# A change to a kernel

A Trainium2 kernel in raw Bass. Each change is traced through the code before it is run; then its result is given, and at the end why.

## The inputs

From the reference program:

~~~python
kernel_name = 'mk_decoder_postln_d2_seqx_r8_98fb0b'
~~~

The reference program's inputs, by name, type and shape:

~~~text
x: float32 [8, 128, 512]
ctx_4096: float32 [8, 128, 512]
mask_1x1xSxS2_ff0: float32 [1, 1, 128, 128]
L0_attn_w_down: float32 [128, 512]
L0_attn_b_down: float32 [128]
L0_attn_w_up: float32 [512, 128]
L0_attn_b_up: float32 [512]
L0_attn_gate1: float32 []
L0_attn_hy_in_w: float32 [552, 128]
L0_attn_hy_conv_w: float32 [288, 1, 7]
L0_attn_hy_conv_b: float32 [288]
L0_attn_hy_dt_bias: float32 [4]
L0_attn_hy_A_log: float32 [4]
L0_attn_hy_D: float32 [4]
L0_attn_hy_fcD_w: float32 [4, 256]
L0_attn_hy_norm_w: float32 [256]
L0_attn_hy_out_w: float32 [128, 256]
L0_xattn_Wq: float32 [1536, 512]
L0_xattn_Wk: float32 [384, 512]
L0_xattn_Wv: float32 [384, 512]
L0_xattn_Wo: float32 [512, 1536]
L0_ffn_gate_w: int32 [512, 1792]
L0_ffn_gate_z: int32 [4, 1792]
L0_ffn_gate_s: float32 [4, 1792]
L0_ffn_up_w: int32 [512, 1792]
L0_ffn_up_z: int32 [4, 1792]
L0_ffn_up_s: float32 [4, 1792]
L0_ffn_down_w: int32 [1792, 512]
L0_ffn_down_z: int32 [14, 512]
L0_ffn_down_s: float32 [14, 512]
L1_attn_w_qkv: float32 [1536, 512]
L1_attn_b_qkv: float32 [1536]
L1_attn_w_out: float32 [512, 512]
L1_attn_b_out: float32 [512]
L1_xattn_Wq: float32 [4096, 512]
L1_xattn_Wk: float32 [1024, 512]
L1_xattn_Wv: float32 [1024, 512]
L1_xattn_Wo: float32 [512, 4096]
L1_xattn_q_norm_w: float32 [128]
L1_xattn_k_norm_w: float32 [128]
L1_ffn_W: float32 [512, 512]
L1_ffn_b: float32 [512]
L1_ffn_A: float32 [8, 16, 512]
L1_ffn_B: float32 [8, 512, 16]
L1_ffn_router_W: float32 [8, 512]
L1_ffn_router_b: float32 [8]
~~~

## The kernel

This version passes the check below. Parts that the changes do not touch are left out, as marked.

~~~python
import math
from contextlib import ExitStack
import numpy as np
import concourse.bass as bass
from concourse import mybir
from concourse.alu_op_type import AluOpType as ALU
FP32 = mybir.dt.float32
F32R = mybir.dt.float32r
INT32 = mybir.dt.int32
ACT = mybir.ActivationFunctionType
AX = mybir.AxisListType.X
P = 128
B, S, D = 8, 128, 512
KC = D // P
TOK = B * S
HALF = 512
LN_EPS = 1e-5
def bc(ap, axis, shape):
    return ap.unsqueeze(axis).to_broadcast(shape)
def raw(ap):
    return ap.bitcast(FP32)
class Memory:
    def __init__(self, sb):
        self.xtok = sb("xtok", [P, B, D])
        self.xT_hi = sb("xT_hi", [P, KC, TOK], F32R)
        self.xT_lo = sb("xT_lo", [P, KC, TOK], F32R)
        self.cT_hi = sb("cT_hi", [P, KC, TOK], F32R)
        self.cT_lo = sb("cT_lo", [P, KC, TOK], F32R)
        self.ident, self.ones = sb("ident", [P, P]), sb("ones", [P, P])
        self.minus_half = sb("minus_half", [P, 32])
        self.stats, self.meanvar = sb("stats", [P, B, 6]), sb("meanvar", [P, B, 2])
        self.var, self.rstd = sb("var", [P, B]), sb("rstd", [P, B])
        self.norm_bank = None
# ... lines 34 to 42 left out
def three(pe, out, a_hi, a_lo, b_hi, b_lo, first, last):
    pe.matmul(out, a_hi, b_hi, start=first, stop=False)
    pe.matmul(out, a_lo, b_hi, start=False, stop=False)
    return pe.matmul(out, a_hi, b_lo, start=False, stop=last)
# ... lines 47 to 49 left out
def norm_vector(dve, m, s, transposed=True):
# ... lines 51 to 56 left out
    dve.tensor_scalar(m.var[:, :], m.meanvar[:, :, 1], LN_EPS, None, ALU.add).then_inc(s["var"], 1)
# ... lines 58 to 67 left out
def norm_gpsimd(pool, m, s):
    pool.wait_ge(s["var"], 1)
    pool.tensor_tensor(m.rstd[:, :], m.var[:, :], m.minus_half[:, 0:B], ALU.pow).then_inc(s["rstd"], 1)
def norm_tensor(pe, m, s):
    for b in range(B):
        pe.wait_ge(s["x"], b + 1)
        if b >= 2:
            pe.wait_ge(s["lo"], b - 1)
        for c in range(KC):
            last = pe.transpose(m.norm_bank[b % 2][:, c * P:(c + 1) * P], m.xtok[:, b, c * P:(c + 1) * P], m.ident[:, :])
        last.then_inc(s["turned"], 1)
def norm_scalar(act, m, s):
    for b in range(B):
        act.wait_ge(s["turned"], b + 1)
        act.activation(m.xT_hi[:, :, b * P:(b + 1) * P], m.norm_bank[b % 2][:, :].rearrange("p (c n) -> p c n", c=KC),
                       ACT.Copy).then_inc(s["hi"], 1)
DM, DIN, DST, NH, HDIM, TAPS = 128, 256, 16, 4, 64, 7
# ... lines 85 to 93 left out
        def sb(name, shape, dt=FP32):
            return ctx.enter_context(nc.sbuf_tensor("hy_" + name, shape, dt))
        def pb(name, n=HALF):
            return ctx.enter_context(nc.psum_tensor("hy_" + name, [P, n], FP32))
# ... lines 98 to 122 left out
        sp = [sb(f"sp{i}", [P, L * 2 * NH]) for i in range(6)]
# ... lines 124 to 137 left out
        bank = [pb(f"bank{i}") for i in range(6)]
        skip_bank = pb("skip_bank", L * NH)
        m.norm_bank = bank[2:4]
# ... lines 141 to 392 left out
class Attention:
    Q = 4
# ... lines 395 to 397 left out
        self.KEYS = key_tiles * P
# ... lines 399 to 403 left out
        self.LAG = 2
# ... lines 405 to 407 left out
def attention_stage(nc, m, io, sem, a):
    wq, wk, wv, wo = (io[w] for w in a.weights)
    G, HD, KT, T, KEYS, NQ, PARTS, U, CH, LAG, Q = a.G, a.HD, a.KT, a.T, a.KEYS, a.NH, a.PARTS, a.U, a.CH, a.LAG, a.Q
    KCH, QS = a.KCH, a.QS
    KW = 2 * HD if a.normed else HD
    scale = 1.0 / math.sqrt(HD)
    with ExitStack() as ctx:
        def sb(name, shape, dt=FP32):
            return ctx.enter_context(nc.sbuf_tensor(f"{a.tag}_{name}", shape, dt))
        def pb(name):
            return ctx.enter_context(nc.psum_tensor(f"{a.tag}_{name}", [P, HALF], FP32))
        raw_w = sb("raw_w", [P, Q * D])
        raw_q, raw_o = raw_w[:, 0:KC * Q * HD].rearrange("p (c n) -> p c n", c=KC), raw_w[0:HD, :].rearrange("p (h n) -> p h n", h=Q)
        q_hi, q_lo = (sb(n, [P, KC, Q * HD], F32R) for n in ("q_hi", "q_lo"))
        raw_kv, kv_hi, kv_lo = (sb(n, [P, KC, KW], dt) for n, dt in (("raw_kv", FP32), ("kv_hi", F32R), ("kv_lo", F32R)))
        o_hi, o_lo = (sb(n, [HD, Q, D], F32R) for n in ("o_hi", "o_lo"))
        qT = sb("qT", [HD, Q, TOK])
        if a.normed:
            kv = sb("kv", [P, T, 2 * HD])
# ... lines 427 to 430 left out
        kT = sb("kT", [HD, T, P])
        prob = sb("prob", [P, 3, NQ, KEYS])
        prT = sb("prT", [P, 2, NQ * KT, P])
        peak = sb("peak", [P, 3, NQ])
        total = sb("total", [P, 3, NQ])
        inv = sb("inv", [P, 3, NQ])
# ... lines 437 to 447 left out
        score = [pb(f"score{i}") for i in range(2)]
        turn = pb("turn")
        mixed = [pb(f"mixed{i}") for i in range(2)]
        rows = pb("rows")
        proj = [pb(f"proj{i}") for i in range(2)]
        m.norm_bank = proj
# ... lines 454 to 461 left out
        with nc.Block() as block:
# ... lines 463 to 468 left out
                def load(g):
                    sp.wait_ge(s["split_kv"], chunks * g)
                    for n, w in ((0, wk), (1, wv))[0:KW // HD]:
                        sp.dma_start(raw_kv[:, :, n * HD:(n + 1) * HD],
                                     w.rearrange("(c p) n -> p c n", p=P)[:, :, bass.ds(g * HD, HD)]).then_inc(s["ld_kv"], 16)
                    sp.wait_ge(s["split_o"], chunks * g)
                    sp.dma_start(raw_q[:, :, :], wq.rearrange("(c p) n -> p c n", p=P)[:, :, bass.ds(g * Q * HD, Q * HD)]).then_inc(s["ld_q"], 16)
                    sp.wait_ge(s["split_q"], chunks * (g + 1))
                    sp.dma_start(raw_o[:, :, :], wo.rearrange("(g h d) n -> g d h n", h=Q, d=HD)[bass.ds(g, 1), :, :, :]
                                 .rearrange("a d h n -> (a d) h n")).then_inc(s["ld_o"], 16)
# ... lines 479 to 486 left out
                def split(w, hi, lo, n, done, turn, high=s["split_hi"]):
                    one = bc(m.ones[0:w.shape[0], 0:1], 2, [w.shape[0], 1, w.shape[2]])
                    pool.tensor_tensor(hi[:, n:n + 1, :], w[:, n:n + 1, :], one, ALU.mult).then_inc(high, 1)
                    pool.wait_ge(high, turn + 1)
                    pool.tensor_tensor(lo[:, n:n + 1, :], w[:, n:n + 1, :], raw(hi[:, n:n + 1, :]), ALU.subtract).then_inc(done, 1)
# ... lines 492 to 569 left out
                    def scores(u):
                        b, h0 = u // PARTS, (u % PARTS) * NQ
                        if u >= 2:
                            pe.wait_ge(s["masked"] if a.normed else s["exp"], U * g + u - 1)
                        for h in range(NQ):
                            last = pe.matmul(score[u % 2][:, h * KEYS:(h + 1) * KEYS], qT[:, h0 + h, b * P:(b + 1) * P],
                                             kT[:, b * KT:(b + 1) * KT, :].rearrange("p t n -> p (t n)"), start=True, stop=True)
                        last.then_inc(s["score"], 1)
# ... lines 578 to 614 left out
                    def out_rows(b):
                        pe.wait_ge(s["out_lo"], U * g + PARTS * (b + 1))
                        pe.wait_ge(s["add"], B * g + b)
                        for h in range(Q):
                            last = three(pe, rows[:, :], out_hi[:, b % 2, h, :], out_lo[:, b % 2, h, :], o_hi[:, h, :], o_lo[:, h, :],
                                         h == 0, h == Q - 1)
                        last.then_inc(s["rows"], 1)
# ... lines 622 to 665 left out
            def _(act):
                def group(g):
# ... lines 668 to 683 left out
                    for j in range(2 * Q):
# ... lines 685 to 687 left out
                        if a.normed and j in a.TURN:
                            i = a.TURN.index(j)
                            act.wait_ge(s["k_turn"], 2 * g + i + 1)
                            act.activation(kT[:, 4 * i:4 * i + 4, :].rearrange("p t n -> p (t n)"), turn[0:HD, :], ACT.Copy,
                                           scale=nw2[:, :]).then_inc(s["kT"], 1)
# ... lines 693 to 716 left out
            def _(dve):
                def peaks(g, u):
                    b = u // PARTS
                    dve.wait_ge(s["score"], U * g + u + 1)
                    if a.normed:
# ... lines 722 to 729 left out
                        src = prob[:, u % 3, :, :]
                    else:
                        src = score[u % 2][:, :].rearrange("p (h n) -> p h n", h=NQ)
                    dve.tensor_reduce(peak[:, u % 3, :], src, AX, ALU.max, negate=True).then_inc(s["peak"], 1)
# ... lines 734 to 780 left out
                    dve.tensor_tensor(m.xtok[:, b, :], m.xtok[:, b, :], rows[:, :], ALU.add).then_inc(s["add"], 1)
# ... lines 782 to 789 left out
def context_stage(nc, m, io, sem):
    with ExitStack() as ctx:
        cT = ctx.enter_context(nc.sbuf_tensor("cT", [P, KC, TOK], FP32))
        ld, hi, lo = sem("c_ld"), sem("c_hi"), sem("c_lo")
# ... lines 794 to 809 left out
MT = 2
TURNS = INNER // (MT * P)
WIDE = MT * P
def ffn0_stage(nc, m, io, sem):
    with ExitStack() as ctx:
        def sb(name, shape, dt=FP32):
            return ctx.enter_context(nc.sbuf_tensor("ff_" + name, shape, dt))
        def pb(name):
            return ctx.enter_context(nc.psum_tensor("ff_" + name, [P, HALF], FP32))
# ... lines 819 to 829 left out
        rows = [pb(f"rows{i}") for i in range(2)]
        m.norm_bank = gate
# ... lines 832 to 836 left out
        with nc.Block() as block:
            @block.sync
            def _(sp):
                def load(g):
                    sp.wait_ge(s["sub_gu"], g)
                    sp.wait_ge(s["w_gu"], g)
                    cols = bass.ds(g * WIDE, WIDE)
# ... lines 844 to 858 left out
            def _(pool):
                def scale(g):
# ... lines 861 to 864 left out
                def low(g):
# ... lines 866 to 876 left out
            def _(pe):
                def group(g):
                    pe.wait_ge(s["lo_gu"], g + 1)
                    for j in range(CHAINS):
                        half, k = j // MT, j % MT
                        cols = slice(half * HALF, (half + 1) * HALF)
# ... lines 883 to 901 left out
            def _(act):
                def group(g):
                    for j in range(CHAINS + 1):
# ... lines 905 to 907 left out
                        if j:
                            n = j - 1
                            half, k = n // MT, n % MT
# ... lines 911 to 918 left out
            def _(dve):
                def subtract(g):
                    dve.wait_ge(s["ld_gu"], 96 * (g + 1))
                    dve.wait_ge(s["lo_gu"], g)
                    dve.tensor_tensor(gu_w[:, :, :, :], gu_q[:, :, :, :], gu_z[:, :, :, :], ALU.subtract).then_inc(s["sub_gu"], 1)
                    dve.wait_ge(s["ld_dn"], 48 * (g + 1))
                    dve.wait_ge(s["lo_dn"], g)
                    dve.tensor_tensor(dn_w[:, :, :], dn_q[:, :, :], dn_z[:, :, :], ALU.subtract).then_inc(s["sub_dn"], 1)
# ... lines 927 to 930 left out
                def high_dn(g):
                    dve.wait_ge(s["w_dn"], g + 1)
                    dve.wait_ge(s["rows"], B * g)
                    dve.tensor_copy(dn_hi[:, :, :], dn_w[:, :, :]).then_inc(s["hi_dn"], 1)
                def group(g, last):
                    for j in range(CHAINS + 1):
# ... lines 937 to 941 left out
                        if j:
                            n = j - 1
                            half, k = n // MT, n % MT
                            dve.wait_ge(s["h_hi"], CHAINS * g + n + 1)
                            dve.tensor_tensor(h_lo[:, k, half * HALF:(half + 1) * HALF], h[:, n % 2, :],
                                              raw(h_hi[:, k, half * HALF:(half + 1) * HALF]), ALU.subtract).then_inc(s["h_lo"], 1)
                        if j == 1 and not last:
                            subtract(g + 1)
                    if not last:
                        high_gu(g + 1)
                    for b in range(B):
                        dve.wait_ge(s["rows"], B * g + b + 1)
                        dve.wait_ge(s["add"], B * g + b)
                        dve.tensor_tensor(m.xtok[:, b, :], m.xtok[:, b, :], rows[b % 2][:, :], ALU.add).then_inc(s["add"], 1)
                    if not last:
                        high_dn(g + 1)
                subtract(0)
                high_gu(0)
                high_dn(0)
                group(0, False)
                with dve.Fori(1, TURNS - 1) as g:
                    group(g, False)
                group(TURNS - 1, True)
                dve.wait_ge(s["add"], B * TURNS)
                norm_vector(dve, m, n2)
AH = 32
# ... lines 968 to 1195 stand in the diff
def lora_stage(nc, m, io, sem):
    with ExitStack() as ctx:
        def sb(name, shape, dt=FP32):
            return ctx.enter_context(nc.sbuf_tensor("lo_" + name, shape, dt))
        def pb(name):
            return ctx.enter_context(nc.psum_tensor("lo_" + name, [P, HALF], FP32))
        WA = D + P
        w_raw, w_hi, w_lo = (sb(n, [P, KC, WA], dt) for n, dt in (("w_raw", FP32), ("w_hi", F32R), ("w_lo", F32R)))
        b_raw, b_hi, b_lo = (sb(n, [P, D], dt) for n, dt in (("b_raw", FP32), ("b_hi", F32R), ("b_lo", F32R)))
        bias = sb("bias", [P, D])
        r_w = sb("r_w", [P, KC, E_])
        r_b = sb("r_b", [B, E_])
        q_hi, q_lo, q = (sb(n, [P, KC, B]) for n in ("q_hi", "q_lo", "q"))
        lg, pr, wide = sb("lg", [B, E_]), sb("pr", [B, E_]), sb("wide", [B, E_, R_])
        pk, tot, inv = (sb(n, [B, 1]) for n in ("pk", "tot", "inv"))
        route = sb("route", [P, B])
        t = sb("t", [P, B, S])
        t_hi, t_lo = (sb(n, [P, B, S], F32R) for n in ("t_hi", "t_lo"))
        low = [pb(f"low{i}") for i in range(2)]
        rows = [pb(f"rows{i}") for i in range(2)]
        small = pb("small")
        s = {n: sem("lo_" + n) for n in (
            "ld_w", "ld_s", "hi", "lo", "chain", "q", "logits", "lg", "exp", "wide", "route", "low", "t_hi",
            "t_lo", "res", "rows", "add", "stored")}
        n5 = norm_sems(sem, "n5")
        with nc.Block() as block:
            @block.sync
            def _(sp):
                sp.dma_start(r_w[:, :, :], io["r_wT"].rearrange("(c p) n -> p c n", p=P)).then_inc(s["ld_s"], 16)
                sp.dma_start(r_b[:, :], io["r_b"].partition_broadcast(B)).then_inc(s["ld_s"], 16)
                sp.dma_start(bias[:, :], io["f_b"].partition_broadcast(P)).then_inc(s["ld_s"], 16)
                sp.dma_start(w_raw[:, :, D:WA], io["f_aT"].rearrange("(c p) n -> p c n", p=P)).then_inc(s["ld_w"], 16)
                sp.dma_start(w_raw[:, :, 0:D], io["f_wT"].rearrange("(c p) n -> p c n", p=P)).then_inc(s["ld_w"], 16)
                sp.dma_start(b_raw[:, :], io["f_bT"]).then_inc(s["ld_w"], 16)
                for b in range(B):
                    sp.wait_ge(n5["x"], b + 1)
                    sp.dma_start(io["out"][b, :, :], m.xtok[:, b, :]).then_inc(s["stored"], 16)
                sp.wait_ge(s["stored"], 16 * B)
            @block.gpsimd
            def _(pool):
                pool.wait_ge(s["ld_w"], 48)
                pool.wait_ge(s["hi"], 2)
                pool.tensor_tensor(w_lo[:, :, :], w_raw[:, :, :], raw(w_hi[:, :, :]), ALU.subtract).then_inc(s["lo"], 1)
                pool.tensor_tensor(b_lo[:, :], b_raw[:, :], raw(b_hi[:, :]), ALU.subtract).then_inc(s["lo"], 1)
# ... lines 1240 to 1277 left out
                dve.tensor_copy(w_hi[:, :, :], w_raw[:, :, :]).then_inc(s["hi"], 1)
                dve.tensor_copy(b_hi[:, :], b_raw[:, :]).then_inc(s["hi"], 1)
# ... lines 1280 to 1296 left out
                dve.tensor_tensor(m.xtok[:, :, :], m.xtok[:, :, :], bc(bias[:, :], 1, [P, B, D]), ALU.add).then_inc(s["res"], 1)
# ... lines 1298 to 1300 left out
                    dve.tensor_tensor(m.xtok[:, b, :], m.xtok[:, b, :], rows[b % 2][:, :], ALU.add).then_inc(s["add"], 1)
# ... lines 1302 to 1306 left out
        def sb(name, shape, dt=FP32):
            return ctx.enter_context(nc.sbuf_tensor(name, shape, dt))
# ... lines 1309 to 1319 left out
    return np.repeat(np.eye(HC, dtype=np.float32), AD, axis=0)
def alibi_bias():
    slopes = np.float32(1.0) / np.power(np.float32(2.0), np.arange(1, AH + 1, dtype=np.float32) * np.float32(8 / AH))
    bias = slopes[:, None] * np.arange(1 - S, 1, dtype=np.float32)[None, :]
# ... lines 1324 to 1349 left out
    arrays, io = {}, {}
# ... lines 1351 to 1353 left out
        io[name] = tensor
# ... lines 1355 to 1358 left out
~~~

## The check

Each version is built for the chip and then run in the instruction-level simulator with its race detector on. The run must end, and the outputs must be finite and agree with the reference within bounds. A version can fail by a data race, a semaphore race, a deadlock, NaN or inf, wrong values, a read of memory that it has not written, or a refusal by the build. The simulator fills memory that was never written with NaN and refuses most reads of bytes that still belong to an earlier tile.

## Change 1, to the kernel above

~~~diff
--- before.py
+++ after.py
@@ -968,228 +968,353 @@
 AD = D // AH
 HC = P // AD
 AC = AH // HC
-AUG = AD + 1
+def batch_stats(dve, m, s, b):
+    dve.bn_stats(m.stats[:, b, :], m.xtok[:, b, :]).then_inc(s["stats"], 1)
+    dve.wait_ge(s["stats"], b + 1)
+    dve.bn_aggr(m.meanvar[:, b, :], m.stats[:, b, :]).then_inc(s["aggr"], 1)
+    dve.wait_ge(s["aggr"], b + 1)
+    dve.tensor_scalar(m.var[:, b:b + 1], m.meanvar[:, b, 1:2], LN_EPS, None, ALU.add).then_inc(s["var"], 1)
+def batch_rstd(pool, m, s, b):
+    pool.wait_ge(s["var"], b + 1)
+    pool.tensor_tensor(m.rstd[:, b:b + 1], m.var[:, b:b + 1], m.minus_half[:, 0:1], ALU.pow).then_inc(s["rstd"], 1)
+def batch_scale(dve, m, s, b):
+    dve.wait_ge(s["rstd"], b + 1)
+    dve.tensor_scalar(m.xtok[:, b, :], m.xtok[:, b, :], m.meanvar[:, b, 0:1], m.rstd[:, b:b + 1],
+                      ALU.subtract, ALU.mult).then_inc(s["x"], 1)
+def batch_turn(pe, m, s, b, bank):
+    pe.wait_ge(s["x"], b + 1)
+    for c in range(KC):
+        last = pe.transpose(bank[:, c * P:(c + 1) * P], m.xtok[:, b, c * P:(c + 1) * P], m.ident[:, :])
+    last.then_inc(s["turned"], 1)
+def batch_high(act, m, s, b, bank):
+    act.wait_ge(s["turned"], b + 1)
+    act.activation(m.xT_hi[:, :, b * P:(b + 1) * P], bank.rearrange("p (c n) -> p c n", c=KC), ACT.Copy).then_inc(s["hi"], 1)
+def batch_low(dve, m, s, b, bank):
+    dve.wait_ge(s["hi"], b + 1)
+    dve.tensor_tensor(m.xT_lo[:, :, b * P:(b + 1) * P], bank.rearrange("p (c n) -> p c n", c=KC),
+                      raw(m.xT_hi[:, :, b * P:(b + 1) * P]), ALU.subtract).then_inc(s["lo"], 1)
 def self_stage(nc, m, io, sem):
+    UNITS = B * AC
+    PAIR = 2 * P
+    ROW = 32
+    PADDED = AH * ROW
+    STEPS = 4 * (B - 1) + 11
+    SMALL = 3 * AC + 2
     with ExitStack() as ctx:
         def sb(name, shape, dt=FP32):
             return ctx.enter_context(nc.sbuf_tensor("sa_" + name, shape, dt))
         def pb(name, n=HALF):
             return ctx.enter_context(nc.psum_tensor("sa_" + name, [P, n], FP32))
-        w_raw, w_hi, w_lo = (sb(n, [P, KC, 2 * P], dt) for n, dt in (("w_raw", FP32), ("w_hi", F32R), ("w_lo", F32R)))
-        o_raw, o_hi, o_lo = (sb(n, [P, KC, D], dt) for n, dt in (("o_raw", FP32), ("o_hi", F32R), ("o_lo", F32R)))
-        bias_qk = sb("bias_qk", [P, 2])
-        bias_v = sb("bias_v", [P, D])
+        w_hi, w_lo = m.cT_hi, m.cT_lo
+        wv_hi, wv_lo, wo_hi, wo_lo = (sb(n, [P, KC, D], F32R) for n in ("wv_hi", "wv_lo", "wo_hi", "wo_lo"))
+        work = sb("work", [P, 3 * KC * D])
+        raw_q, raw_k, raw_v = (work[:, n * KC * D:(n + 1) * KC * D].rearrange("p (c n) -> p c n", c=KC) for n in range(3))
+        prob = work[:, 0:3 * HC * S].rearrange("p (a h n) -> p a h n", a=3, h=HC)
+        prT = work[:, 3 * HC * S:5 * HC * S].rearrange("p (a h n) -> p a h n", a=2, h=HC)
+        KEYS = AC * 2 * PAIR
+        kv = sb("kv", [P, 2, KEYS + 2 * PADDED])
+        k_own = kv[:, :, 0:KEYS].rearrange("p a (c n s) -> p a c n s", c=AC, n=2)
+        v_pad = kv[:, :, KEYS:KEYS + 2 * PADDED].rearrange("p a (i x) -> p a i x", i=2)
+        raw_o = kv[:, 1, 0:KC * D].rearrange("p (c n) -> p c n", c=KC)
+        raw_c = kv[:, 0, :].rearrange("p (c n) -> p c n", c=KC)
+        qT = sb("qT", [P, 2, AC, PAIR])
+        alibi = sb("alibi", [P, AC, HC, S])
+        oT_hi, oT_lo = (sb(n, [P, 2, AC, P], F32R) for n in ("oT_hi", "oT_lo"))
+        own, par = sb("own", [P, HC]), sb("par", [P, 2])
+        bias = sb("bias", [P, 3, AC])
+        kb = sb("kb", [P, AC, 2])
         bias_o = sb("bias_o", [P, D])
-        own = sb("own", [P, HC])
-        alibi = sb("alibi", [P, HC, S])
-        qT, kT = sb("qT", [P, TOK]), sb("kT", [P, TOK])
-        k_own = sb("k_own", [P, 2, HC, S])
-        v = sb("v", [P, B, AH, AUG])
-        prob = sb("prob", [P, 3, HC, S])
-        prT = sb("prT", [P, HC, S])
-        peak = sb("peak", [P, 3, HC])
-        inv = sb("inv", [P, HC])
-        o_tok = sb("o_tok", [P, 2, HC, AD])
-        oT_hi, oT_lo = (sb(n, [P, KC, TOK], F32R) for n in ("oT_hi", "oT_lo"))
-        score = [pb(f"score{i}", HC * S) for i in range(2)]
+        peak, total, inv = (sb(n, [P, 3, HC]) for n in ("peak", "total", "inv"))
+        score = pb("score", 4 * HALF)
+        score4 = score[:, :].rearrange("p (j n) -> p j n", j=4)
         turn = pb("turn", HC * S)
         pv = pb("pv")
-        back = pb("back")
-        proj = [turn[:, 0:HALF], turn[:, HALF:2 * HALF]]
-        m.norm_bank = proj
+        proj = pb("proj")
         s = {n: sem("sa_" + n) for n in (
-            "ld_w", "ld_qk", "ld_v", "ld_o", "ld_own", "ld_alibi", "split_hi", "split", "o_hi", "o_lo",
-            "ld_wv", "wv_hi", "wv_lo", "ones", "v_proj", "proj", "v", "qk", "k_own", "score", "masked", "peak", "exp", "turn", "prT", "pv", "inv",
-            "o_tok", "back", "oT_hi", "oT_lo", "res", "rows", "add")}
+            "ld_q", "ld_k", "ld_v", "ld_o", "ld_small", "ld_alibi", "ld_c", "q_hi", "q_lo", "k_hi", "k_lo", "v_hi", "v_lo",
+            "o_hi", "o_lo", "par", "kb", "zeros", "res", "proj", "q", "qk", "vt", "score", "masked", "peak", "exp_a", "sub",
+            "exp_b", "tot", "inv", "norm", "turn", "prT", "pv", "oT_hi", "oT_lo", "rows", "add", "c_hi", "c_lo")}
         n3 = norm_sems(sem, "n3")
-        LAG = 2
-        PROJ = 4
+        def pair_qk(pe, p, c, q_out, k_out):
+            cols = slice(p * PAIR, (p + 1) * PAIR)
+            for n, out in ((0, q_out), (1, k_out)):
+                if out is None:
+                    continue
+                for k in range(KC):
+                    f = slice(n * D + c * P, n * D + (c + 1) * P)
+                    last = three(pe, out, w_hi[:, k, f], w_lo[:, k, f], m.xT_hi[:, k, cols], m.xT_lo[:, k, cols], k == 0, k == KC - 1)
+            return last
+        def batch_v(pe, b, out):
+            for k in range(KC):
+                last = three(pe, out, m.xT_hi[:, k, b * P:(b + 1) * P], m.xT_lo[:, k, b * P:(b + 1) * P],
+                             wv_hi[:, k, :], wv_lo[:, k, :], k == 0, k == KC - 1)
+            return last
+        def evac_k(act, p, c, src):
+            for n in range(2):
+                last = act.activation(k_own[:, p % 2, c, n, :], src, ACT.Identity, bias=kb[:, c, n:n + 1], scale=par[:, n:n + 1])
+            last.then_inc(s["qk"], 1)
+        def evac_q(act, p, c, src):
+            return act.activation(qT[:, p % 2, c, :], src, ACT.Identity, bias=bias[:, 0, c:c + 1])
+        def evac_v(act, b, src):
+            heads = src.rearrange("p (a n d) -> p a n d", n=2, d=AD)
+            blocks = v_pad[:, b // 2 % 2, b % 2, :].rearrange("p (a x) -> p a x", x=2 * ROW)
+            act.activation(blocks[:, :, 0:AD], heads[:, :, 0, :], ACT.Copy)
+            act.activation(blocks[:, :, 2 * ROW - AD:2 * ROW], heads[:, :, 1, :], ACT.Copy).then_inc(s["vt"], 1)
         with nc.Block() as block:
             @block.sync
             def _(sp):
-                sp.dma_start(own[:, :], io["own"]).then_inc(s["ld_own"], 16)
-                sp.dma_start(o_raw[:, :, :], io["w_qkvT"].rearrange("(c p) n -> p c n", p=P)[:, :, 2 * D:3 * D]).then_inc(s["ld_wv"], 16)
-                sp.dma_start(bias_v[:, :], io["b_qkv"][2 * D:3 * D].partition_broadcast(P)).then_inc(s["ld_v"], 16)
-                sp.dma_start(bias_o[:, :], io["b_out"].partition_broadcast(P)).then_inc(s["ld_o"], 16)
-                def load(c):
-                    sp.wait_ge(s["split"], c)
-                    for n in range(2):
-                        sp.dma_start(w_raw[:, :, n * P:(n + 1) * P],
-                                     io["w_qkvT"].rearrange("(c p) n -> p c n", p=P)[:, :, bass.ds(c * P + n * D, P)]).then_inc(s["ld_w"], 16)
-                    sp.wait_ge(s["qk"], 4 * c)
-                    for n in range(2):
-                        sp.dma_start(bias_qk[:, n:n + 1], io["b_qkv"][bass.ds(c * P + n * D, P)].rearrange("(p a) -> p a", a=1)).then_inc(s["ld_qk"], 16)
-                    sp.wait_ge(s["masked"], B * c)
-                    sp.dma_start(alibi[:, :, :], io["alibi"].rearrange("(c h) q k -> c q h k", h=HC)[bass.ds(c, 1), :, :, :]
-                                 .rearrange("a q h k -> (a q) h k")).then_inc(s["ld_alibi"], 16)
-                load(0)
-                sp.wait_ge(s["wv_lo"], 1)
-                sp.dma_start(o_raw[:, :, :], io["w_oT"].rearrange("(c p) n -> p c n", p=P)).then_inc(s["ld_o"], 16)
-                with sp.Fori(1, AC) as c:
-                    load(c)
+                cols = io["w_qkvT"].rearrange("(c p) n -> p c n", p=P)
+                sp.dma_start(raw_q, cols[:, :, 0:D]).then_inc(s["ld_q"], 16)
+                sp.dma_start(raw_k, cols[:, :, D:2 * D]).then_inc(s["ld_k"], 16)
+                sp.dma_start(raw_v, cols[:, :, 2 * D:3 * D]).then_inc(s["ld_v"], 16)
+                for c in range(AC):
+                    sp.dma_start(alibi[:, c, :, :], io["alibi"].rearrange("(c h) q k -> c q h k", h=HC)[c, :, :, :]).then_inc(s["ld_alibi"], 16)
+                sp.dma_start(raw_o, io["w_oT"].rearrange("(c p) n -> p c n", p=P)).then_inc(s["ld_o"], 16)
+                ctxT = io["ctxT"].rearrange("(c p) n -> p c n", p=P)
+                sp.wait_ge(s["score"], UNITS - 2 * AC)
+                sp.dma_start(raw_c[:, 0:2, :], ctxT[:, 0:2, :]).then_inc(s["ld_c"], 16)
+                sp.wait_ge(s["pv"], UNITS - 2 * AC)
+                sp.dma_start(raw_c[:, 2:4, :], ctxT[:, 2:4, :]).then_inc(s["ld_c"], 16)
             @block.gpsimd
             def _(pool):
-                def split(c):
-                    pool.wait_ge(s["ld_w"], 32 * (c + 1))
-                    pool.wait_ge(s["proj"], PROJ * c)
-                    pool.tensor_tensor(w_hi[:, :, :], w_raw[:, :, :], bc(m.ones[:, 0:1], 2, [P, KC, 2 * P]), ALU.mult).then_inc(s["split_hi"], 1)
-                    pool.wait_ge(s["split_hi"], c + 1)
-                    pool.tensor_tensor(w_lo[:, :, :], w_raw[:, :, :], raw(w_hi[:, :, :]), ALU.subtract).then_inc(s["split"], 1)
-                def chunk(c, last):
-                    for b in range(B):
-                        if b == 0:
-                            pool.wait_ge(s["qk"], 4 * c + 2)
-                        pool.wait_ge(s["score"], B * c + max(b - 1, 0))
-                        pool.tensor_tensor(k_own[:, b % 2, :, :], bc(kT[:, b * P:(b + 1) * P], 1, [P, HC, S]),
-                                           bc(own[:, :], 2, [P, HC, S]), ALU.mult).then_inc(s["k_own"], 1)
-                        if b == 3 and not last:
-                            split(c + 1)
-                pool.memset(v[:, :, :, :], 1.0).then_inc(s["ones"], 1)
-                split(0)
-                pool.wait_ge(s["ld_own"], 16)
-                chunk(0, False)
-                with pool.Fori(1, AC - 1) as c:
-                    chunk(c, False)
-                chunk(AC - 1, True)
-                norm_gpsimd(pool, m, n3)
+                zeros = kv[:, :, KEYS:KEYS + 2 * PADDED].rearrange("p a (y x) -> p a y x", x=2 * ROW)
+                for a in range(2):
+                    pool.memset(zeros[:, a, :, AD:2 * ROW - AD], 0.0).then_inc(s["zeros"], 1)
+                pool.wait_ge(s["k_hi"], 1)
+                pool.tensor_tensor(w_lo[:, :, D:2 * D], raw_k, raw(w_hi[:, :, D:2 * D]), ALU.subtract).then_inc(s["k_lo"], 1)
+                pool.wait_ge(s["o_hi"], 1)
+                pool.tensor_tensor(wo_lo[:, :, :], raw_o, raw(wo_hi[:, :, :]), ALU.subtract).then_inc(s["o_lo"], 1)
+                pool.wait_ge(s["ld_small"], 16 * SMALL)
+                for b in range(B):
+                    pool.tensor_tensor(m.xtok[:, b, :], m.xtok[:, b, :], bias_o[:, :], ALU.add).then_inc(s["res"], 1)
+                for t in range(STEPS):
+                    if t >= 9 and (t - 9) % 4 == 0:
+                        batch_rstd(pool, m, n3, (t - 9) // 4)
+                    u = t - 1
+                    if 0 <= u < UNITS:
+                        pool.wait_ge(s["inv"], u + 1)
+                        pool.tensor_tensor(prob[:, u % 3, :, :], prob[:, u % 3, :, :], bc(inv[:, u % 3, :], 2, [P, HC, S]), ALU.mult).then_inc(s["norm"], 1)
+                    if t < UNITS:
+                        half = prob[:, t % 3, HC // 2:HC, :]
+                        pool.wait_ge(s["peak"], t + 1)
+                        pool.tensor_tensor(half, half, bc(peak[:, t % 3, HC // 2:HC], 2, [P, HC // 2, S]), ALU.add).then_inc(s["sub"], 1)
+                    if UNITS - 4 <= t < UNITS:
+                        k = t - (UNITS - 4)
+                        pool.wait_ge(s["c_hi"], k + 1)
+                        pool.tensor_tensor(m.cT_lo[:, k, :], raw_c[:, k, :], raw(m.cT_hi[:, k, :]), ALU.subtract).then_inc(s["c_lo"], 1)
             @block.tensor
             def _(pe):
-                def chunk(c):
-                    pe.wait_ge(s["split"], c + 1)
-                    for j in range(PROJ):
-                        if j >= 2:
-                            pe.wait_ge(s["qk"], 4 * c + j - 1)
-                        n, half = 1 - j // 2, j % 2
-                        cols = slice(half * HALF, (half + 1) * HALF)
-                        for k in range(KC):
-                            last = three(pe, proj[j % 2], w_hi[:, k, n * P:(n + 1) * P], w_lo[:, k, n * P:(n + 1) * P],
-                                         m.xT_hi[:, k, cols], m.xT_lo[:, k, cols], k == 0, k == KC - 1)
-                        last.then_inc(s["proj"], 1)
-                    for b in range(B + LAG + 1):
-                        u = b - LAG
-                        if 0 <= u < B:
-                            pe.wait_ge(s["exp"], B * c + u + 1)
-                            for n in range(HC):
-                                last = pe.transpose(turn[:, n * P:(n + 1) * P], prob[:, u % 3, n, :], m.ident[:, :])
-                            last.then_inc(s["turn"], 1)
-                        if b < B:
-                            pe.wait_ge(s["k_own"], B * c + b + 1)
-                            if b == 0:
-                                pe.wait_ge(s["qk"], 4 * (c + 1))
-                            if b >= 2:
-                                pe.wait_ge(s["masked"], B * c + b - 1)
-                            for n in range(2):
-                                last = pe.matmul(score[b % 2][:, n * HALF:(n + 1) * HALF], qT[:, b * P:(b + 1) * P],
-                                                 k_own[:, b % 2, :, :].rearrange("p h n -> p (h n)")[:, n * HALF:(n + 1) * HALF],
-                                                 start=True, stop=True)
-                            last.then_inc(s["score"], 1)
-                        if u >= 1:
-                            pe.wait_ge(s["o_tok"], B * c + u)
-                            pe.wait_ge(s["oT_lo"], B * c + u - 1)
-                            pe.transpose(back[:, 0:P], o_tok[:, (u - 1) % 2, :, :].rearrange("p h d -> p (h d)"), m.ident[:, :]).then_inc(s["back"], 1)
-                        if 0 <= u < B:
-                            pe.wait_ge(s["prT"], B * c + u + 1)
-                            for n in range(HC):
-                                last = pe.matmul(pv[:, n * AUG:(n + 1) * AUG], prT[:, n, :], v[:, u, bass.ds(c * HC + n, 1), :].rearrange("p a d -> p (a d)"),
-                                                 start=True, stop=True)
-                            last.then_inc(s["pv"], 1)
-                pe.wait_ge(s["wv_lo"], 1)
-                for t in range(B):
-                    if t >= 2:
-                        pe.wait_ge(s["v"], t - 1)
-                    for k in range(KC):
-                        last = three(pe, proj[t % 2], m.xT_hi[:, k, t * P:(t + 1) * P], m.xT_lo[:, k, t * P:(t + 1) * P],
-                                     o_hi[:, k, :], o_lo[:, k, :], k == 0, k == KC - 1)
-                    last.then_inc(s["v_proj"], 1)
-                pe.wait_ge(s["v"], B)
-                chunk(0)
-                with pe.Fori(1, AC) as c:
-                    chunk(c)
-                pe.wait_ge(s["oT_lo"], AC * B)
-                pe.wait_ge(s["o_lo"], 1)
-                for b in range(B):
-                    if b >= 2:
-                        pe.wait_ge(s["add"], b - 1)
-                    for k in range(KC):
-                        last = three(pe, score[b % 2][:, 0:HALF], oT_hi[:, k, b * P:(b + 1) * P], oT_lo[:, k, b * P:(b + 1) * P],
-                                     o_hi[:, k, :], o_lo[:, k, :], k == 0, k == KC - 1)
+                def scores(u):
+                    b, c = u // AC, u % AC
+                    p, i = b // 2, b % 2
+                    pe.wait_ge(s["qk"], 4 * p + c + 1)
+                    if u >= 2:
+                        pe.wait_ge(s["masked"], u - 1)
+                    for j in range(4):
+                        rows = slice(ROW * j, ROW * (j + 1))
+                        bank = score[:, j * HALF + (u % 2) * PAIR:j * HALF + (u % 2 + 1) * PAIR]
+                        last = pe.matmul(bank.rearrange("p (n k) -> p n k", n=2),
+                                         qT[rows, p % 2, c, i * P:(i + 1) * P],
+                                         k_own[rows, p % 2, c, :, i * P:(i + 1) * P], start=True, stop=True)
+                    last.then_inc(s["score"], 1)
+                def turned(u):
+                    pe.wait_ge(s["norm"], u + 1)
+                    if u:
+                        pe.wait_ge(s["prT"], u)
+                    for h in range(HC):
+                        last = pe.transpose(turn[:, h * P:(h + 1) * P], prob[:, u % 3, h, :], m.ident[:, :])
+                    last.then_inc(s["turn"], 1)
+                def values(u):
+                    b, c = u // AC, u % AC
+                    pe.wait_ge(s["prT"], u + 1)
+                    pe.wait_ge(s["vt"], b + 1)
+                    if u >= 4:
+                        pe.wait_ge(s["oT_lo"], u - 3)
+                    for n in range(2):
+                        for j in range(4):
+                            h = c * HC + 2 * j + n
+                            last = pe.matmul(pv[ROW * j:ROW * (j + 1), (u % 4) * P:(u % 4 + 1) * P],
+                                             v_pad[:, b // 2 % 2, b % 2, h * ROW:(h + 1) * ROW],
+                                             prT[:, u % 2, 2 * j + n, :], start=n == 0, stop=n == 1)
+                    last.then_inc(s["pv"], 1)
+                def out_rows(b):
+                    pe.wait_ge(s["oT_lo"], AC * (b + 1))
+                    pe.wait_ge(s["o_lo"], 1)
+                    for c in range(AC):
+                        last = three(pe, proj[:, :], oT_hi[:, b % 2, c, :], oT_lo[:, b % 2, c, :], wo_hi[:, c, :], wo_lo[:, c, :],
+                                     c == 0, c == AC - 1)
                     last.then_inc(s["rows"], 1)
-                norm_tensor(pe, m, n3)
+                pe.wait_ge(s["q_lo"], 1)
+                for c in range(AC):
+                    pair_qk(pe, 0, c, score[:, c * HALF:c * HALF + PAIR], None).then_inc(s["proj"], 1)
+                pe.wait_ge(s["k_lo"], 1)
+                for c in range(AC):
+                    pair_qk(pe, 0, c, None, score[:, c * HALF + PAIR:(c + 1) * HALF]).then_inc(s["proj"], 1)
+                pe.wait_ge(s["v_lo"], 1)
+                for i in range(2):
+                    batch_v(pe, i, turn[:, i * HALF:(i + 1) * HALF]).then_inc(s["proj"], 1)
+                pe.wait_ge(s["qk"], AC)
+                pe.wait_ge(s["zeros"], 2)
+                for t in range(STEPS):
+                    k, p = t % 8, t // 8 + 1
+                    fill = p < B // 2
+                    if t < UNITS:
+                        scores(t)
+                    if 0 <= t - 2 < UNITS:
+                        if t == 2:
+                            pe.wait_ge(s["vt"], 2)
+                        turned(t - 2)
+                    if t >= 10 and k in (2, 6):
+                        if fill:
+                            pe.wait_ge(s["qk"], 4 * p + (2 if k == 2 else 4))
+                        batch_turn(pe, m, n3, (t - 10) // 4, proj[:, :])
+                    if 0 <= t - 3 < UNITS:
+                        values(t - 3)
+                    if fill and k in (0, 1, 4, 5):
+                        c = {0: 0, 1: 1, 4: 2, 5: 3}[k]
+                        if k == 0 and t >= 8 or k == 4 and t >= 8:
+                            pe.wait_ge(s["add"], (t - 8) // 4 + 1)
+                        elif k == 4:
+                            pe.wait_ge(s["vt"], 2 * p + 1)
+                        elif k in (1, 5):
+                            pe.wait_ge(s["qk"], 4 * p + c)
+                        pair_qk(pe, p, c, proj[:, 0:PAIR], proj[:, PAIR:HALF]).then_inc(s["proj"], 1)
+                    if fill and k in (2, 6):
+                        if t >= 10:
+                            pe.wait_ge(n3["lo"], (t - 10) // 4 + 1)
+                        else:
+                            pe.wait_ge(s["qk"], 4 * p + (2 if k == 2 else 4))
+                        batch_v(pe, 2 * p + (k == 6), proj[:, :]).then_inc(s["proj"], 1)
+                    if t >= 7 and k in (3, 7) and (t - 7) // 4 < B:
+                        if fill:
+                            pe.wait_ge(s["vt"], 2 * p + (1 if k == 3 else 2))
+                        elif t >= 11:
+                            pe.wait_ge(n3["lo"], (t - 11) // 4 + 1)
+                        out_rows((t - 7) // 4)
             @block.scalar
             def _(act):
-                def chunk(c):
-                    act.wait_ge(s["ld_qk"], 32 * (c + 1))
-                    act.wait_ge(s["score"], B * c)
-                    act.wait_ge(s["k_own"], B * c)
-                    for j in range(4):
-                        n, half = 1 - j // 2, j % 2
-                        act.wait_ge(s["proj"], PROJ * c + j + 1)
-                        act.activation((kT if n else qT)[:, half * HALF:(half + 1) * HALF], proj[j % 2], ACT.Identity,
-                                       bias=bias_qk[:, n:n + 1]).then_inc(s["qk"], 1)
-                    for b in range(B + LAG):
-                        u = b - LAG
-                        if u >= 0:
-                            act.wait_ge(s["turn"], B * c + u + 1)
-                            act.wait_ge(s["pv"], B * c + u)
-                            act.activation(prT[:, :, :].rearrange("p h n -> p (h n)"), turn[:, :], ACT.Copy).then_inc(s["prT"], 1)
-                        if b < B:
-                            act.wait_ge(s["peak"], B * c + b + 1)
-                            for n in range(HC):
-                                last = act.activation(prob[:, b % 3, n, :], prob[:, b % 3, n, :], ACT.Exp, bias=peak[:, b % 3, n:n + 1])
-                            last.then_inc(s["exp"], 1)
-                chunk(0)
-                with act.Fori(1, AC) as c:
-                    chunk(c)
-                norm_scalar(act, m, n3)
+                act.dma_start(own[:, :], io["own"]).then_inc(s["ld_small"], 16)
+                for n in range(3):
+                    for c in range(AC):
+                        f = n * D + c * P
+                        act.dma_start(bias[:, n, c:c + 1], io["b_qkv"][f:f + P].rearrange("(p a) -> p a", a=1)).then_inc(s["ld_small"], 16)
+                act.dma_start(bias_o[:, :], io["b_out"].partition_broadcast(P)).then_inc(s["ld_small"], 16)
+                act.wait_ge(s["ld_k"], 16)
+                act.activation(w_hi[:, :, D:2 * D], raw_k, ACT.Copy).then_inc(s["k_hi"], 1)
+                act.wait_ge(s["ld_small"], 16 * SMALL)
+                act.wait_ge(s["kb"], 1)
+                for c in range(AC):
+                    act.wait_ge(s["proj"], c + 1)
+                    evac_q(act, 0, c, score[:, c * HALF:c * HALF + PAIR])
+                for c in range(AC):
+                    act.wait_ge(s["proj"], AC + c + 1)
+                    evac_k(act, 0, c, score[:, c * HALF + PAIR:(c + 1) * HALF])
+                act.wait_ge(s["ld_o"], 16)
+                act.activation(wo_hi[:, :, :], raw_o, ACT.Copy).then_inc(s["o_hi"], 1)
+                for i in range(2):
+                    act.wait_ge(s["proj"], 2 * AC + i + 1)
+                    evac_v(act, i, turn[:, i * HALF:(i + 1) * HALF])
+                def evac(t):
+                    k, p = t % 8, t // 8 + 1
+                    n = 6 * (p - 1) + (k if k < 3 else k - 1) + 2 * AC + 2
+                    if p >= B // 2:
+                        return
+                    if k in (0, 1, 4, 5):
+                        c = {0: 0, 1: 1, 4: 2, 5: 3}[k]
+                        act.wait_ge(s["proj"], n + 1)
+                        if t == 0:
+                            act.wait_ge(s["o_lo"], 1)
+                        if p >= 2:
+                            act.wait_ge(s["score"], 8 * (p - 1))
+                        evac_q(act, p, c, proj[:, 0:PAIR])
+                        evac_k(act, p, c, proj[:, PAIR:HALF])
+                    elif k in (2, 6):
+                        act.wait_ge(s["proj"], n + 1)
+                        if p >= 2:
+                            act.wait_ge(s["pv"], 8 * (p - 2) + 4 * (1 + (k == 6)))
+                        evac_v(act, 2 * p + (k == 6), proj[:, :])
+                for t in range(STEPS):
+                    if t:
+                        evac(t - 1)
+                    u = t - 2
+                    if 0 <= u < UNITS:
+                        act.wait_ge(s["turn"], u + 1)
+                        if u >= 2:
+                            act.wait_ge(s["pv"], u - 1)
+                        act.activation(prT[:, u % 2, :, :].rearrange("p h n -> p (h n)"), turn[:, :], ACT.Copy).then_inc(s["prT"], 1)
+                    if t >= 10 and (t - 10) % 4 == 0:
+                        batch_high(act, m, n3, (t - 10) // 4, proj[:, :])
+                    u = t - 3
+                    if 0 <= u < UNITS:
+                        b, c = u // AC, u % AC
+                        act.wait_ge(s["pv"], u + 1)
+                        if b >= 2:
+                            act.wait_ge(s["rows"], b - 1)
+                        act.activation(oT_hi[:, b % 2, c, :], pv[:, (u % 4) * P:(u % 4 + 1) * P], ACT.Identity,
+                                       bias=bias[:, 2, c:c + 1]).then_inc(s["oT_hi"], 1)
+                    if t < UNITS:
+                        act.wait_ge(s["peak"], t + 1)
+                        for h in range(HC // 2):
+                            last = act.activation(prob[:, t % 3, h, :], prob[:, t % 3, h, :], ACT.Exp, bias=peak[:, t % 3, h:h + 1],
+                                                  accum_out=total[:, t % 3, h:h + 1])
+                        last.then_inc(s["exp_a"], 1)
+                        act.wait_ge(s["sub"], t + 1)
+                        act.activation(prob[:, t % 3, HC // 2:HC, :], prob[:, t % 3, HC // 2:HC, :], ACT.Exp).then_inc(s["exp_b"], 1)
             @block.vector
             def _(dve):
-                dve.wait_ge(s["ld_wv"], 16)
-                dve.tensor_copy(o_hi[:, :, :], o_raw[:, :, :]).then_inc(s["wv_hi"], 1)
-                dve.wait_ge(s["wv_hi"], 1)
-                dve.tensor_tensor(o_lo[:, :, :], o_raw[:, :, :], raw(o_hi[:, :, :]), ALU.subtract).then_inc(s["wv_lo"], 1)
-                dve.wait_ge(s["ones"], 1)
+                dve.wait_ge(s["ld_q"], 16)
+                dve.tensor_copy(w_hi[:, :, 0:D], raw_q).then_inc(s["q_hi"], 1)
+                dve.wait_ge(s["q_hi"], 1)
+                dve.tensor_tensor(w_lo[:, :, 0:D], raw_q, raw(w_hi[:, :, 0:D]), ALU.subtract).then_inc(s["q_lo"], 1)
+                dve.wait_ge(s["ld_small"], 16 * SMALL)
+                dve.tensor_reduce(par[:, :], own[:, :].rearrange("p (a n) -> p n a", n=2), AX, ALU.add).then_inc(s["par"], 1)
+                dve.wait_ge(s["par"], 1)
+                dve.tensor_tensor(kb[:, :, :], bc(bias[:, 1, :], 2, [P, AC, 2]), bc(par[:, :], 1, [P, AC, 2]), ALU.mult).then_inc(s["kb"], 1)
                 dve.wait_ge(s["ld_v"], 16)
-                for t in range(B):
-                    dve.wait_ge(s["v_proj"], t + 1)
-                    dve.tensor_tensor(v[:, t, :, 0:AD], proj[t % 2].rearrange("p (h d) -> p h d", h=AH),
-                                      bias_v[:, :].rearrange("p (h d) -> p h d", h=AH), ALU.add).then_inc(s["v"], 1)
-                dve.wait_ge(s["ld_o"], 32)
-                dve.tensor_copy(o_hi[:, :, :], o_raw[:, :, :]).then_inc(s["o_hi"], 1)
-                dve.wait_ge(s["o_hi"], 1)
-                dve.tensor_tensor(o_lo[:, :, :], o_raw[:, :, :], raw(o_hi[:, :, :]), ALU.subtract).then_inc(s["o_lo"], 1)
-                dve.tensor_tensor(m.xtok[:, :, :], m.xtok[:, :, :], bc(bias_o[:, :], 1, [P, B, D]), ALU.add).then_inc(s["res"], 1)
-                def chunk(c):
-                    dve.wait_ge(s["ld_alibi"], 16 * (c + 1))
-                    for b in range(B + LAG + 1):
-                        if b < B:
-                            dve.wait_ge(s["score"], B * c + b + 1)
-                            dve.scalar_tensor_tensor(prob[:, b % 3, :, :], score[b % 2][:, :].rearrange("p (h n) -> p h n", h=HC),
-                                                     1.0 / math.sqrt(AD), alibi[:, :, :], ALU.mult, ALU.add).then_inc(s["masked"], 1)
-                            dve.wait_ge(s["masked"], B * c + b + 1)
-                            dve.tensor_reduce(peak[:, b % 3, :], prob[:, b % 3, :, :], AX, ALU.max, negate=True).then_inc(s["peak"], 1)
-                        u = b - LAG
-                        if u >= 1:
-                            dve.wait_ge(s["back"], B * c + u)
-                            cols = oT_hi[:, bass.ds(c, 1), (u - 1) * P:u * P].rearrange("p a n -> p (a n)")
-                            low = oT_lo[:, bass.ds(c, 1), (u - 1) * P:u * P].rearrange("p a n -> p (a n)")
-                            dve.tensor_scalar(cols, back[:, 0:P], 1.0, None, ALU.mult).then_inc(s["oT_hi"], 1)
-                            dve.wait_ge(s["oT_hi"], B * c + u)
-                            dve.tensor_tensor(low, back[:, 0:P], raw(cols), ALU.subtract).then_inc(s["oT_lo"], 1)
-                        if 0 <= u < B:
-                            got = pv[:, 0:HC * AUG].rearrange("p (h d) -> p h d", h=HC)
-                            dve.wait_ge(s["pv"], B * c + u + 1)
-                            dve.reciprocal(inv[:, :], got[:, :, AD]).then_inc(s["inv"], 1)
-                            dve.wait_ge(s["inv"], B * c + u + 1)
-                            dve.tensor_tensor(o_tok[:, u % 2, :, :], got[:, :, 0:AD], bc(inv[:, :], 2, [P, HC, AD]), ALU.mult).then_inc(s["o_tok"], 1)
-                chunk(0)
-                with dve.Fori(1, AC) as c:
-                    chunk(c)
-                dve.wait_ge(s["res"], 1)
-                for b in range(B):
-                    dve.wait_ge(s["rows"], b + 1)
-                    dve.tensor_tensor(m.xtok[:, b, :], m.xtok[:, b, :], score[b % 2][:, 0:HALF], ALU.add).then_inc(s["add"], 1)
-                dve.wait_ge(s["add"], B)
-                norm_vector(dve, m, n3)
+                dve.tensor_copy(wv_hi[:, :, :], raw_v).then_inc(s["v_hi"], 1)
+                dve.wait_ge(s["v_hi"], 1)
+                dve.tensor_tensor(wv_lo[:, :, :], raw_v, raw(wv_hi[:, :, :]), ALU.subtract).then_inc(s["v_lo"], 1)
+                dve.wait_ge(s["ld_alibi"], 16 * AC)
+                dve.wait_ge(s["res"], B)
+                for t in range(STEPS):
+                    u = t - 1
+                    if 0 <= u < UNITS:
+                        dve.wait_ge(s["exp_b"], u + 1)
+                        dve.tensor_reduce(total[:, u % 3, HC // 2:HC], prob[:, u % 3, HC // 2:HC, :], AX, ALU.add).then_inc(s["tot"], 1)
+                        dve.wait_ge(s["exp_a"], u + 1)
+                        dve.wait_ge(s["tot"], u + 1)
+                        dve.reciprocal(inv[:, u % 3, :], total[:, u % 3, :]).then_inc(s["inv"], 1)
+                    if t < UNITS:
+                        dve.wait_ge(s["score"], t + 1)
+                        if t >= 3:
+                            dve.wait_ge(s["turn"], t - 2)
+                        c, at = t % AC, (t % 2) * PAIR
+                        dve.scalar_tensor_tensor(prob[:, t % 3, :, :].rearrange("p (j n) k -> p j (n k)", n=2), score4[:, :, at:at + PAIR],
+                                                 1.0 / math.sqrt(AD), alibi[:, c, :, :].rearrange("p (j n) k -> p j (n k)", n=2),
+                                                 ALU.mult, ALU.add).then_inc(s["masked"], 1)
+                        dve.wait_ge(s["masked"], t + 1)
+                        dve.tensor_reduce(peak[:, t % 3, :], prob[:, t % 3, :, :], AX, ALU.max, negate=True).then_inc(s["peak"], 1)
+                    if t >= 8 and (t - 8) % 4 == 0 and (t - 8) // 4 < B:
+                        b = (t - 8) // 4
+                        dve.wait_ge(s["rows"], b + 1)
+                        dve.tensor_tensor(m.xtok[:, b, :], m.xtok[:, b, :], proj[:, :], ALU.add).then_inc(s["add"], 1)
+                        dve.wait_ge(s["add"], b + 1)
+                        batch_stats(dve, m, n3, b)
+                    if t >= 9 and (t - 9) % 4 == 0:
+                        batch_scale(dve, m, n3, (t - 9) // 4)
+                    if t >= 10 and (t - 10) % 4 == 0:
+                        batch_low(dve, m, n3, (t - 10) // 4, proj[:, :])
+                    u = t - 3
+                    if 0 <= u < UNITS:
+                        b, c = u // AC, u % AC
+                        dve.wait_ge(s["oT_hi"], u + 1)
+                        dve.scalar_tensor_tensor(oT_lo[:, b % 2, c, :], pv[:, (u % 4) * P:(u % 4 + 1) * P], bias[:, 2, c:c + 1],
+                                                 raw(oT_hi[:, b % 2, c, :]), ALU.add, ALU.subtract).then_inc(s["oT_lo"], 1)
+                    if UNITS - 4 <= t < UNITS:
+                        k = t - (UNITS - 4)
+                        dve.wait_ge(s["ld_c"], 32)
+                        dve.tensor_copy(m.cT_hi[:, k, :], raw_c[:, k, :]).then_inc(s["c_hi"], 1)
+                dve.wait_ge(s["c_lo"], KC)
 E_, R_ = 8, 16
 SCALING = 2.0
 Q_FIRST, Q_END = 107, S - 1
~~~

### Trace

1. Hunks, in order.
- Constants: `AUG` goes; AD=16, HC=8, AC=4 remain.
- Seven `batch_*` helpers do the norm per batch on `m.stats`, `m.meanvar`, `m.var`, `m.rstd`, `m.xtok`, `m.xT_hi`, `m.xT_lo`.
- Allocations: weights in `m.cT_hi/lo`; `work` carries raw weights, then `prob` and `prT`; `kv` carries `k_own`, `v_pad`, `raw_o`, `raw_c`. PSUM: `score` 4 banks, `turn` 2, `pv` 1, `proj` 1.
- 41 semaphores replace 34.
- The sync, gpsimd, tensor, scalar and vector bodies become unrolled 39-step pipelines (STEPS = 4*7+11), UNITS=32.

2. Space. PSUM is 4+2+1+1 = 8 banks, exactly full. Shared SBUF bytes: xtok 16384, four 16384 tensors 65536, ident and ones 1024, minus_half 128, small ones 320, giving 83392. Stage: wv/wo 32768, work 24576, kv 2*4096*4 = 32768, qT 8192, alibi 16384, oT 8192, bias_o 2048, rest 408, giving 125336. The sum is 208728, against the about 208 KiB the Trainium skill's SBUF page gives. It fits by about 4,100 bytes, if the omitted lines hold no other large live tensor.

3. Does reuse of `work` race? `prob` is floats 0..3071 (raw_q, half of raw_k), `prT` 3072..5119 (raw_k, raw_v). DVE writes `prob` after `dve.wait_ge(s["score"], t + 1)`; PE passed `q_lo`, `k_lo`, `v_lo` before score 0. The last raw readers precede those increments. `prT` follows `turn`, later on the same PE. Ordered.

4. `raw_o` is `kv[:,1,0:2048]`, the bytes of `k_own` slot 1. Pair 1 first lands there in evac(0), after `act.wait_ge(s["o_lo"], 1)`. `raw_c[:, 0:2]` is `k_own` slot 0: loaded after score 24, so units 16..23 of pair 2 have been read. `raw_c[:, 2:4]` is `v_pad` slot 0, loaded after pv 24. Writing `m.cT_hi` at step 28 follows score 29, while the last weight reads are at PE step 21. Safe.

5. Never-written bytes in `v_pad`? Each 64-float pair has columns 16..47 zeroed by the memset, and `evac_v` fills 0..15 and 48..63. Complete, and PE waits `zeros` 2 and `vt`.

6. Arithmetic. `par` holds each row's head parity; `evac_k` gives par*k + bias*par. Score row tile j contracts 32 rows, heads 2j and 2j+1, with each parity masked, so bank j holds heads 2j+n. `values` writes row 32j+16n+d for head 2j+n, accumulating n=0 then 1 in one quadrant; the other parity adds zero. The clear at `start=n == 0` touches no open group. The v bias is added after softmax, whose probabilities are normalised first, so it is equivalent. Heads 4..7 get `+ peak` (negated maximum) on GpSimd and then plain Exp. Values match.

7. Operand legality. Row tiles start at 0/32/64/96 with lhsT and rhs on the same rows, and outputs at 32j: the Trainium skill's TensorE page permits these positions. Different row tiles go to four different banks. GpSimd touches only SBUF.

8. Rotations. `prob[t%3]`: DVE waits `turn` t-2. `prT[u%2]`: ACT waits pv u-1. `pv` quarter u%4: PE waits oT_lo u-3. `oT[b%2]`: ACT waits rows b-1. `qT`/`k_own`: score 8(p-1), covering pair p-2. `v_pad`: pv 8(p-2)+4 or +8. `inv[u%3]` is covered by DVE's wait for `turn` one step earlier. All cover the prior reader.

9. `proj` by hand. t=0 fresh; t=1 waits qk 5; t=2 qk 6; t=4 vt 3; t=5 qk 7; t=6 qk 8; t=7 vt 4 then rows 0; t=8 add 1; t=9 qk 9; t=10 qk 10, transpose, then lo 1 before `batch_v`; t=11 vt 5. Late: t=27 waits lo 5, and t=30 waits x 6, which follows add 6. Last: t=35 lo 7, rows 7; t=38 transposes batch 7. ACT's count at t=0 is n=10, waiting proj 11: ten initial increments plus one. It agrees.

10. Deadlock? At t=10 PE needs qk 10, from evac(9) at the head of ACT step 10. ACT then needs turn 9, already issued in PE step 10, and `turned` 1, issued before the `lo` wait. DVE step 10 needs score 11, issued first. GpSimd step 9 does rstd 0 from DVE step 8 before norm 8. The startup chain k_hi, k_lo, proj 8, o_hi, o_lo advances. Step 28: `c_hi` comes after `sub` of the same step. No cycle.

11. Semaphore totals: ld_small 14 transfers = SMALL; alibi 4; ld_c 32. Each is waited at full count. `stats`/`aggr` in `norm_sems`, and `io["ctxT"]`, stand on omitted lines.

12. Bank sharing. Unit t writes half t%2 of all four score banks after masked t-1, while DVE may still read unit t-1 in the other half. `pv` quarters and the first q/k evacuation do the same. Bytes are disjoint, but the PSUM page calls a same-bank, same-quadrant overlap of two engines a collision on the chip. Nothing orders these accesses. Whether the race detector reports disjoint columns cannot be read from the code, so this stays open.

13. Weighing. Byte ordering, counts, values and progress all close. The riskiest new access is the shared score bank; `pe.wait_ge(s["masked"], u - 1)` closes it for bytes, not for the bank. The forecast is a narrow pass, with a bank conflict the leading alternative.

Verdict before the run: it passes the check (chance of passing: 54 in 100).

### Result

The version failed with a data race.

~~~text
PsumBankConflict: PSUM bank conflict (core 0): Activation READ(sa_score) and the earlier PE WRITE(sa_score) both use PSUM bank 0, partitions 0-31, and nothing orders them: the earlier instruction is PE instruction #3162 and engine Activation is only synchronized with PE instructions through #3114.
Prior Instruction I-4594 :  PE Matmult out=[dt.float32@sa_score_set+256:[[2048, 128], [1, 256]]] in=[dt.float32r@xT_lo_set+3072:[[4096, 128], [1, 256]], dt.float32r@cT_hi_set+3584:[[4096, 128], [1, 128]]] start_tensor_calc=False stop_tensor_calc=True tile_size=(128, 128) tile_position=(0, 0)  update:S[sa_proj]++1
Current Instruction I-6078 : ACT Activation wait:S[sa_proj]>=1 out=[dt.float32@sa_qT_set:[[2048, 128], [1, 256]]] in=[dt.float32@sa_score_set:[[2048, 128], [1, 256]], dt.float32@sa_bias_set:[[12, 128], [1, 1]], 1, 0] func=ActivationFunctionType.Identity 
~~~

## Trying a fix

Step 12 left this open: bank 0 holds q and, at +256, k; ACT waits `sa_proj` 1 (PE #3114) while PE #3162 writes k. Score halves and `pv` quarters repeat the slip, so a repair must order engines by bank in all three places.

~~~diff
--- before.py
+++ after.py
@@ -1109,6 +1109,6 @@
                     p, i = b // 2, b % 2
                     pe.wait_ge(s["qk"], 4 * p + c + 1)
-                    if u >= 2:
-                        pe.wait_ge(s["masked"], u - 1)
+                    if u:
+                        pe.wait_ge(s["masked"], u)
                     for j in range(4):
                         rows = slice(ROW * j, ROW * (j + 1))
@@ -1129,6 +1129,6 @@
                     pe.wait_ge(s["prT"], u + 1)
                     pe.wait_ge(s["vt"], b + 1)
-                    if u >= 4:
-                        pe.wait_ge(s["oT_lo"], u - 3)
+                    if u:
+                        pe.wait_ge(s["oT_lo"], u)
                     for n in range(2):
                         for j in range(4):
@@ -1205,8 +1205,6 @@
                 act.wait_ge(s["kb"], 1)
                 for c in range(AC):
-                    act.wait_ge(s["proj"], c + 1)
+                    act.wait_ge(s["proj"], AC + c + 1)
                     evac_q(act, 0, c, score[:, c * HALF:c * HALF + PAIR])
-                for c in range(AC):
-                    act.wait_ge(s["proj"], AC + c + 1)
                     evac_k(act, 0, c, score[:, c * HALF + PAIR:(c + 1) * HALF])
                 act.wait_ge(s["ld_o"], 16)
~~~

ACT now reads a startup bank after both its writes. `scores(u)` follows the DVE read of unit u-1, and `values(u)` follows `oT_lo` of u-1, which also separates ACT from DVE in `pv`. The new waits reach only DVE step t-1, whose needs PE meets by step t-1, so no cycle appears. `proj` and `turn` are already ordered by bank. The run stopped early, so a later hidden fault is the main risk. Chance of passing: 74 in 100.

The patched version passed the check.

The pass bears out order by bank as the cure; no chip ran it. PE gives up writing a unit's score half or `pv` quarter while the previous unit's is read, and ACT gives up evacuating q before that bank's k chain. No run tested the three hunks apart. The forecast's "reach only DVE step t-1" is false of the startup wait, which is for PE's k chain.

## Why change 1 failed

The PSUM page's rule decides the case: two engines that use one bank and quadrant must be ordered, whatever the columns. Before the change `score[b % 2]` alternated between separate tensors and the projections between two banks of `turn`. Each `pv` write but the very first came after `pe.wait_ge(s["o_tok"], B * c + u)`. A chip would be harmed when the accesses overlap: the page reports `PSUM_COLLISION` and mostly wrong reads. Whether they overlap in time was not run.

The trace in hindsight. Step 12 found the hazard, including "the first q/k evacuation", and wrote "Nothing orders these accesses". It then left the verdict open because "Whether the race detector reports disjoint columns cannot be read from the code". The check as printed does not name a bank conflict, so the code alone did not settle what the detector reports. The PSUM page, though, measures collisions at disjoint columns, which was reason to count the unordered pair as a fault. Step 13 turned an unordered pair into a narrow pass.

Step 8's "All cover the prior reader" holds for bytes only. Its `pv` wait, `oT_lo` u-3, leaves PE writing one quarter while ACT or DVE may read another quarter of the same bank.

Step 12's other pairs are the same fault by the printed waits, though the message does not name them; the patched version orders them too. Step 1 miscounts the norm helpers: there are six (`batch_stats`, `batch_rstd`, `batch_scale`, `batch_turn`, `batch_high`, `batch_low`), not seven, since `batch_v` is a projection inside `self_stage`. Step 1 also counts the sync body among the 39-step pipelines, but that body has no loop over `STEPS`. Neither slip has a bearing on the fault.

To carry over. When a change lets several values share one PSUM bank by splitting its columns, check that any two accesses of one bank and quadrant by different engines (PE, ACT, DVE) are ordered, reads against reads and the startup evacuation included, since disjoint columns do not separate the engines.
